# A change to a kernel

A Trainium2 kernel in raw Bass. Each change is traced through the code before it is run; then its result is given, and at the end why.

## The inputs

From the reference program:

~~~python
kernel_name = 'mk_flamingo_gated_d1_seqx_r4_fb8cf6'
~~~

The reference program's inputs, by name, type and shape:

~~~text
x: float32 [16, 256, 512]
ctx_2048: float32 [16, 256, 512]
g_xattn: float32 [1]
g_ffn: float32 [1]
L0_xattn_ssm_kernel: float32 [32, 512]
L0_xattn_D: float32 [32]
L0_ffn_conv_w: float32 [512, 2]
L0_ffn_Wq: float32 [512, 256]
L0_ffn_Wk: float32 [512, 256]
L0_ffn_Wv: float32 [512, 512]
L0_ffn_Wg: float32 [512, 512]
L0_ffn_router_w: float32 [16, 32, 2]
L0_ffn_Wout: float32 [512, 512]
~~~

## The kernel

This version passes the check below. Parts that the changes do not touch are left out, as marked.

~~~python
from contextlib import ExitStack
import numpy as np
import concourse.bass as bass
from concourse import mybir
ALU = mybir.AluOpType
ACT = mybir.ActivationFunctionType
F32 = mybir.dt.float32
F32R = mybir.dt.float32r
AX_X = mybir.AxisListType.X
P = 128
EPS = 1e-5
C_ID, C_MASK, C_RANK, C_COS, C_SIN, C_COLS = 0, 128, 256, 384, 400, 416
C_ANTI, C_CENTRE, C_IND, C_END = 416, 544, 672, 676
def view(ap, dims):
    return bass.AP(tensor=ap.tensor, offset=ap.offset, ap=[ap.ap[0]] + dims)
def can_wait(value):
    return not isinstance(value, int) or value > 0
def flamingo_gated_layer(nc, x, ctx_t, g_xattn, g_ffn, ssm_kernel, ssm_D, conv_w, Wq, Wk, Wv_t, Wg,
                         router_w, Wout, consts, out):
    NB, ROWS, L = x.shape
    HD = NB // 2
    NH = ROWS // HD
    CH = L // P
    RH, HDV, RATIO = router_w.shape
    DK = Wq.shape[1]
    HDK = DK // RH
    DV = RH * HDV
    NROT = HD // 2
    PAIRS = RH // 2
    FULL = NROT * HD * NB
    HALF = HD // 2 * NB
    EXT = (HD + NROT) * NB
    ROW = HD * NB
# ... lines 34 to 36 left out
    PROJ = G0 + DV
    xg = x.rearrange("b (h j) l -> h j b l", j=HD)
    og = out.rearrange("b (h j) l -> h j b l", j=HD)
    taps_dram = nc.dram_tensor("taps_dram", (NH, 2, P + L), F32, kind="Internal")
    with ExitStack() as stack:
        def sb(name, *free):
            return stack.enter_context(nc.sbuf_tensor(name, [P, *free], F32))
        def parts(name, *free):
            return [stack.enter_context(nc.sbuf_tensor(f"{name}_{k}", [P, *free], F32R)) for k in ("high", "low")]
        def setup_sb(name, *free):
            return setup.enter_context(nc.sbuf_tensor(name, [P, *free], F32))
        def sem(name):
            return stack.enter_context(nc.semaphore(name))
        const = sb("const", C_COLS)
# ... lines 51 to 68 left out
        kv_pair = stack.enter_context(nc.sbuf_tensor("kv_pair", [P, 2, 2, CH, FULL + HALF], F32R))
        kv_p = [kv_pair[:, k, :, :, :] for k in range(2)]
        y_last = sb("y_last", CH, HALF)
        toep = stack.enter_context(nc.sbuf_tensor("toep", [P, 2, 2, L], F32R))
        z_terms = sb("z_terms", CH, 8 * ROW)
# ... lines 74 to 76 left out
        ve2 = sb("ve2", 1)
        rstd2 = sb("rstd2", 1)
        nmu2 = sb("nmu2", 1)
        nmr2 = sb("nmr2", 1)
        z = sb("z", L)
        ad = sb("ad", RH)
        u = sb("u", RH)
        sel = sb("sel", 2, RH, RATIO)
        th = sb("th", RH)
        th1 = sb("th1", RH)
        rth1 = sb("rth1", RH)
        ratio = sb("ratio", RH)
        eps_w = sb("eps_w", RH)
        o_var = sb("o_var", RH)
        o_ve = sb("o_ve", RH)
        o_rstd = sb("o_rstd", RH)
        setup = ExitStack()
        taps = setup_sb("taps", P + L)
        taps_p = setup.enter_context(nc.sbuf_tensor("taps_p", [P, 2, P + L], F32R))
# ... lines 96 to 105 left out
        anti = z_terms[:, CH - 1, L:L + P]
        d_first = z_terms[:, CH - 1, L + P:L + P + 1]
        y_raw = sb("y_raw", CH, P)
        z_sum = y_raw
        yT_p = parts("yT", CH, P)
        qk_sb = sb("qk_sb", 2 * RH, HDK)
        rot_a = sb("rot_a", 2 * RH, HDK)
        rot_b = sb("rot_b", 2 * RH, HDK)
        v_sb = sb("v_sb", DV)
        gate_sb = sb("gate_sb", DV)
        qke = sb("qke", 2 * RH, RATIO * HDK)
        qeT = sb("qeT", CH, P)
        keT = sb("keT", CH, P)
        out_sb = sb("out_sb", 2, L)
        gated = sb("gated", DV)
        oT = sb("oT", CH, P)
        o_sq = sb("o_sq", RH, HDV)
        gatedT_p = parts("gatedT", CH, P)
        att = sb("att", CH, CH, P)
        bank = [stack.enter_context(nc.psum_tensor(f"bank{i}", [P, 512], F32)) for i in range(8)]
        ident = const[:, C_ID:C_ID + P]
        mask = const[:, C_MASK:C_MASK + P]
        rank = const[:, C_RANK:C_RANK + P]
# ... lines 129 to 134 left out
        taps_d, taps_high, taps_ready, gates_ready = (
            sem("taps_d"), sem("taps_high"), sem("taps_ready"), sem("gates_ready"))
# ... lines 137 to 144 left out
        gatedT_ps, zT_ps, out_ps, logit_ps, q_ps, v_ps, g_ps, cnt_ps = (
            sem(n) for n in ("gatedT_ps", "zT_ps", "out_ps", "logit_ps", "q_ps", "v_ps", "g_ps", "cnt_ps"))
        conv_ps = [sem(f"conv_ps{i}") for i in range(CH)]
        qeT_ps, keT_ps, qT_ps, xo_ps, oT_ps, o_ps = (
            sem(n) for n in ("qeT_ps", "keT_ps", "qT_ps", "xo_ps", "oT_ps", "o_ps"))
        attn_ps = [sem(f"attn_ps{i}") for i in range(CH)]
        gatedT_high, y_cur, y_ready, th_ready, qk_copied, v_copied, gate_ready = (
            sem(n) for n in ("gatedT_high", "y_cur", "y_ready", "th_ready", "qk_copied", "v_copied", "gate_ready"))
# ... lines 153 to 157 left out
        rot_prod, rot_ready, rstd1_ready, rstd2_ready, o_rstd_ready = (
            sem(n) for n in ("rot_prod", "rot_ready", "rstd1_ready", "rstd2_ready", "o_rstd_ready"))
        kv_ready = [sem(f"kv_ready{i}") for i in range(CH)]
        mul_done = [sem(f"mul_done{i}") for i in range(CH)]
        mask_done = [sem(f"mask_done{i}") for i in range(CH)]
        y_low, gatedT_ready = sem("y_low"), sem("gatedT_ready")
        sum_done = [sem(f"sum_done{i}") for i in range(CH)]
        (mul_last, y_conv, out_ready, ad_ready, u_ready, th1_ready, rth1_ready, ratio_ready, eps_ready,
         qke_ready, bn1_done, mv1_done, ve1_ready, nmr1_ready, qn_ready, x2_ready, bn2_done, mv2_done,
         ve2_ready, nmr2_ready, z_ready, o_summed, o_ve_ready, o_normed, gated_ready) = (
            sem(n) for n in ("mul_last", "y_conv", "out_ready", "ad_ready", "u_ready", "th1_ready", "rth1_ready",
                             "ratio_ready", "eps_ready", "qke_ready", "bn1_done", "mv1_done", "ve1_ready",
                             "nmr1_ready", "qn_ready", "x2_ready", "bn2_done", "mv2_done", "ve2_ready",
                             "nmr2_ready", "z_ready", "o_summed", "o_ve_ready", "o_normed", "gated_ready"))
        FIRST, LAST = -2, NH
        def run(eng, step):
            def peeled(h):
                step(h // 2, h % 2, h % 4, 0 <= h - 1, 0 <= h < NH, 0 <= h + 1 < NH, h + 2 < NH)
            for h in range(FIRST, LAST + 1):
                peeled(h)
        SCORE_BANKS = (2, 4, 5, 3)
        V_BANKS = (4, 5, 6, 3)
        PASSES = ((0, 0), (0, 1), (1, 0))
        block = stack.enter_context(nc.Block())
        @block.sync
        def _(eng):
# ... lines 184 to 193 left out
            eng.dma_start(kx[:, 1, :, :], ctx_t[1]).then_inc(s_kx[1], 16)
            eng.wait_ge(taps_ready, 2)
            eng.dma_start(taps_dram.ap(), taps_p[0:NH, :, :].bitcast(F32)).then_inc(s_taps_out, 16)
            eng.wait_ge(s_taps_out, 16)
            def toeplitz(p, h):
                src = taps_dram.ap()[h, 0, :]
                src = bass.AP(tensor=src.tensor, offset=src.offset + 1, ap=[[1, P], [P + L, 2], [1, L]])
                eng.dma_start(toep[:, p, :, :].bitcast(F32), src).then_inc(s_toep[p], 16)
            def step(t, p, q, tail, back, front, pre):
                h = 2 * t + p
                if pre:
# ... lines 205 to 223 left out
        def _(eng):
            def transpose4(dst, src, last):
                for c in range(CH):
                    ins = nc.tensor.transpose(dst[:, c * P:(c + 1) * P], src(c), ident)
                ins.then_inc(last, 1)
            def transpose_sums(h1):
                for c in range(CH):
                    eng.wait_ge(sum_done[c], h1 + 1)
                    ins = nc.tensor.transpose(bank[2][:, c * P:(c + 1) * P], z_sum[:, c, :], ident)
                ins.then_inc(xo_ps, 1)
            def conv(p, lc, h1):
                for mc in range(lc + 1):
                    if lc == mc:
                        eng.wait_ge(kv_ready[mc], h1 + 1)
                    for i, (a, b) in enumerate(PASSES):
                        ins = nc.tensor.matmul(bank[lc % 2][:, :], toep[:, 1 - p, a, (lc - mc) * P:(lc - mc + 1) * P],
                                               kv_p[b][:, 1 - p, mc, 0:FULL],
                                               start=(mc == 0 and i == 0), stop=(mc == lc and i == len(PASSES) - 1))
                        if mc == lc and i == len(PASSES) - 1:
                            ins.then_inc(conv_ps[lc], 1)
            def conv_last(p, h1):
                eng.wait_ge(kv_ready[CH - 1], h1 + 1)
                both = bank[2][:, :].rearrange("p (k n) -> p k n", k=2)
                for diag in range(CH):
                    taps_block = slice(diag * P, (diag + 1) * P)
                    nc.tensor.matmul(both[:, :, diag * HALF:CH * HALF], toep[:, 1 - p, 0, taps_block],
                                     kv_pair[:, :, 1 - p, 0:CH - diag, FULL:FULL + HALF],
                                     start=(diag == 0), stop=False, skip_group_check=True)
                    ins = nc.tensor.matmul(both[:, 0, diag * HALF:CH * HALF], toep[:, 1 - p, 1, taps_block],
                                           kv_pair[:, 0, 1 - p, 0:CH - diag, FULL:FULL + HALF],
                                           start=False, stop=(diag == CH - 1), skip_group_check=True)
                ins.then_inc(conv_last_ps, 1)
            def project(dst, src_p, w_p, c0, cols, done, low_ready, value, passes=range(len(PASSES))):
                for i in passes:
                    a, b = PASSES[i]
                    if a == 1:
                        eng.wait_ge(low_ready, value)
                    for c in range(CH):
                        ins = nc.tensor.matmul(dst[:, 0:cols], src_p[a][:, c, :], w_p[b][:, c, c0:c0 + cols],
                                               start=(i == 0 and c == 0), stop=(i == len(PASSES) - 1 and c == CH - 1))
                        if i == len(PASSES) - 1 and c == CH - 1:
                            ins.then_inc(done, 1)
            def prepare_logit_weights():
                eng.wait_ge(s_wv, 16)
                eng.wait_ge(router_step, 2)
                n = P // HDV
                for c in range(CH):
                    for d in range(CH):
                        ins = nc.tensor.matmul(bank[7][:, c * RH + d * n:c * RH + (d + 1) * n], wv_t[:, d, c * P:(c + 1) * P],
                                               router_h[:, d, :], start=True, stop=True)
                ins.then_inc(logit_w_ps, 1)
            def prepare_value_weights():
                for c in range(CH):
                    for d in range(CH):
                        ins = nc.tensor.matmul(bank[V_BANKS[c]][:, d * P:(d + 1) * P], wv_t[:, d, c * P:(c + 1) * P],
                                               prep[:, 0:P], start=True, stop=True)
                    ins.then_inc(v_w_ps, 1)
            eng.wait_ge(s_consts, 16)
            def step(t, p, q, tail, back, front, pre):
                h = 2 * t + p
                def attention_output():
                    for r in range(CH):
                        eng.wait_ge(mask_done[r], h)
                    eng.wait_ge(v_copied, h)
                    for c in range(CH):
                        for r in range(CH):
                            i = CH * c + r
                            ins = nc.tensor.matmul(bank[4][r * HDV:(r + 1) * HDV, c * P:(c + 1) * P],
                                                   v_sb[:, i * HDV:(i + 1) * HDV], att[:, r, c, :], start=True, stop=True)
                    ins.then_inc(oT_ps, 1)
                def scores():
                    eng.wait_ge(qeT_sb, h + 1)
                    eng.wait_ge(keT_sb, h + 1)
                    eng.wait_ge(gate_ready, h + 1)
                    if front:
                        eng.wait_ge(x2_ready, h + 2)
# ... lines 300 to 307 left out
                if back:
                    eng.wait_ge(z_ready, h + 1)
                    if can_wait(h):
                        eng.wait_ge(keT_sb, h)
# ... lines 312 to 341 left out
                if back:
# ... lines 343 to 351 left out
                    project(bank[6], yT_p, w_all_p, K0, DK + RH, logit_ps, y_low, h + 1, passes=(0, 1))
                    project(bank[3], yT_p, w_all_p, 0, DK, q_ps, y_low, h + 1, passes=(2,))
                    project(bank[6], yT_p, w_all_p, K0, DK + RH, logit_ps, y_low, h + 1, passes=(2,))
                if front:
                    eng.wait_ge(mul_done[1], h + 2)
                    conv(p, 3, h + 1)
                if back:
                    eng.wait_ge(u_ready, h + 1)
                    eng.wait_ge(qk_copied, h + 1)
                    nc.tensor.matmul(bank[6][:, 0:RH], rank, u[:, :], start=True, stop=True).then_inc(cnt_ps, 1)
                if pre and h != -1:
                    eng.wait_ge(qn_ready, h + 3)
                    if front:
                        eng.wait_ge(mul_last, h + 2)
                    transpose4(bank[2], lambda c: qn[:, c * P:(c + 1) * P], qT_ps)
                if back:
                    if can_wait(h):
                        eng.wait_ge(o_normed, h)
                    project(bank[4], yT_p, w_all_p, V0, DV, v_ps, y_low, h + 1)
                if tail:
                    eng.wait_ge(gated_ready, h)
                    if back:
                        eng.wait_ge(y_conv, h + 1)
                    else:
                        eng.wait_ge(keT_sb, h)
                    transpose4(bank[7], lambda c: gated[:, c * P:(c + 1) * P], gatedT_ps)
                if h == -1:
                    prepare_logit_weights()
# ... lines 380 to 389 left out
                if h == -1:
                    eng.wait_ge(qn_ready, h + 3)
                    transpose4(bank[0], lambda c: qn[:, c * P:(c + 1) * P], qT_ps)
                    prepare_value_weights()
                if back:
                    eng.wait_ge(qke_ready, h + 1)
                    transpose4(bank[3], lambda c: qke[:, 4 * c:4 * c + 4, :], qeT_ps)
                    if tail:
                        eng.wait_ge(gatedT_ready, h)
                    transpose4(bank[7], lambda c: qke[:, RH + 4 * c:RH + 4 * c + 4, :], keT_ps)
                if tail:
                    if h == 1:
                        eng.wait_ge(wout_low, 1)
                    eng.wait_ge(gatedT_high, h)
                    if back:
                        eng.wait_ge(ratio_ready, h + 1)
# ... lines 406 to 412 left out
        def _(eng):
            eng.dma_start(const[:, :], consts[:, 0:C_COLS]).then_inc(s_consts, 16)
            eng.dma_start(prep[:, :], consts[:, C_CENTRE:C_END]).then_inc(s_prep, 16)
            eng.dma_start(router[:, :, :], router_w.rearrange("h v r -> (h v) r").rearrange("(c p) r -> p c r", p=P)
                          ).then_inc(s_prep, 16)
            def round_weights(c0, cols, src, loaded, n, done):
                eng.wait_ge(loaded, 16 * n)
                eng.activation(w_all_p[0][:, :, c0:c0 + cols], src[:, :, :], ACT.Copy).then_inc(done, 1)
            def round_logit_weights():
                eng.wait_ge(logit_w_ps, 1)
                eng.activation(w_all_p[0][:, :, LOG0:V0], bank[7][:, 0:CH * RH].rearrange("p (c n) -> p c n", c=CH), ACT.Copy
                               ).then_inc(logit_high, 1)
            def round_value_weights(c):
                eng.wait_ge(v_w_ps, c + 1)
                eng.activation(w_all_p[0][:, c, V0:G0], bank[V_BANKS[c]][:, :], ACT.Copy).then_inc(v_high, 1)
            def output_weights_high():
                eng.wait_ge(s_wout, 16)
                eng.activation(w_out_p[0][:, :, :], w_out[:, :, :], ACT.Copy).then_inc(wout_high, 1)
            def extend(dst, src, done):
                psum = src[:, :].rearrange("p (c n) -> p c n", c=CH)
                eng.activation(dst[:, :, 0:ROW], psum, ACT.Copy)
                eng.activation(dst[:, :, ROW:EXT], psum[:, :, 0:EXT - ROW], ACT.Copy).then_inc(done, 1)
            def kv_round(p, c, h2):
                eng.wait_ge(kv_made[c], h2 + 1)
                if can_wait(h2 - 1):
                    eng.wait_ge(conv_ps[CH - 1], h2 - 1)
                    eng.wait_ge(conv_last_ps, h2 - 1)
                eng.activation(kv_p[0][:, p, c, :], kv[:, c % 2, :], ACT.Copy).then_inc(kv_high[c], 1)
            def step(t, p, q, tail, back, front, pre):
# ... lines 442 to 465 left out
                if first_step:
                    eng.wait_ge(taps_d, 1)
                    eng.activation(taps_p[0:NH, 0, :], taps[0:NH, :], ACT.Copy).then_inc(taps_high, 1)
                    eng.dma_start(w_qk[:, :, 0:DK], Wq.rearrange("(c p) n -> p c n", p=P)).then_inc(s_wqk, 16)
                    eng.dma_start(w_qk[:, :, DK:2 * DK], Wk.rearrange("(c p) n -> p c n", p=P)).then_inc(s_wqk, 16)
                if back:
                    eng.wait_ge(y_conv, h + 1)
# ... lines 473 to 477 left out
                if tail:
                    eng.wait_ge(o_ps, h)
                    if can_wait(h - 1):
                        eng.wait_ge(o_summed, h - 1)
                    eng.activation(o_sq[:, :, :], bank[4][:, :].rearrange("p (a n) -> p a n", n=HDV), ACT.Square
                                   ).then_inc(o_squared, 1)
                if front:
                    eng.wait_ge(conv_last_ps, h + 2)
                    if can_wait(h + 1):
                        eng.wait_ge(mul_last, h + 1)
                    eng.activation(y_last[:, :, :], bank[2][:, CH * HALF:2 * CH * HALF].rearrange("p (c n) -> p c n", c=CH),
                                   ACT.Copy).then_inc(last_copied, 1)
                if h == 0:
                    round_weights(G0, DV, w_g, s_wg, 1, g_high)
                if back:
                    eng.wait_ge(q_ps, h + 1)
                    if can_wait(h):
                        eng.wait_ge(rot_prod, 3 * h)
                    eng.activation(qk_sb[:, 0:RH, :], bank[3][:, 0:DK].rearrange("p (a n) -> p a n", n=HDK),
                                   ACT.Silu)
                    eng.wait_ge(logit_ps, h + 1)
                    eng.activation(qk_sb[:, RH:2 * RH, :], bank[6][:, 0:DK].rearrange("p (a n) -> p a n", n=HDK),
                                   ACT.Copy).then_inc(qk_copied, 1)
                    if can_wait(h):
                        eng.wait_ge(rth1_ready, h)
                    eng.activation(ad[:, :], bank[6][:, DK:DK + RH], ACT.Abs).then_inc(ad_ready, 1)
                    eng.wait_ge(ad_ready, h + 1)
                    eng.activation(th[:, :], ad[:, :], ACT.Tanh, scale=0.5).then_inc(th_ready, 1)
# ... lines 506 to 543 left out
                if tail:
                    eng.wait_ge(gatedT_ps, h)
                    if can_wait(h - 1):
                        eng.wait_ge(out_ps, h - 1)
                    eng.activation(gatedT_p[0][:, :, :], bank[7][:, :].rearrange("p (c n) -> p c n", c=CH), ACT.Copy
                                   ).then_inc(gatedT_high, 1)
                if back:
                    eng.wait_ge(g_ps, h + 1)
                    if can_wait(h):
                        eng.wait_ge(gated_ready, h)
                    eng.activation(gate_sb[:, :], bank[5][:, :], ACT.Silu).then_inc(gate_ready, 1)
                if pre and h != -1:
                    kv_round(p, 2, h + 2)
                if back:
                    eng.wait_ge(qeT_ps, h + 1)
                    if can_wait(h):
                        for r in range(CH):
                            eng.wait_ge(attn_ps[r], h)
                    eng.activation(qeT[:, :, :], bank[3][:, :].rearrange("p (c n) -> p c n", c=CH), ACT.Copy
                                   ).then_inc(qeT_sb, 1)
                    eng.wait_ge(keT_ps, h + 1)
                    eng.activation(keT[:, :, :], bank[7][:, :].rearrange("p (c n) -> p c n", c=CH), ACT.Copy
                                   ).then_inc(keT_sb, 1)
                if pre and h != -1:
                    kv_round(p, 3, h + 2)
                if front:
                    eng.wait_ge(rstd2_ready, h + 2)
                    eng.activation(nmr2[:, :], nmu2[:, :], ACT.Copy, scale=rstd2[:, 0:1]).then_inc(nmr2_ready, 1)
                    if can_wait(h + 1):
                        eng.wait_ge(zT_ps, h + 1)
                    eng.wait_ge(nmr2_ready, h + 2)
                    eng.activation(z[:, :], x2[:, (q + 1) % 4, :], ACT.Identity, scale=rstd2[:, 0:1], bias=nmr2[:, 0:1]
                                   ).then_inc(z_ready, 1)
                if h == -1:
                    for c in range(CH):
# ... lines 579 to 581 left out
        def _(eng):
            eng.memset(minus_half[:, :], -0.5).then_inc(half_ready, 1)
            eng.wait_ge(half_ready, 1)
            def products(t, p, c, h2):
                if c == 0:
                    eng.wait_ge(s_kx[p], 16 * (t + 2))
                if c >= 2:
                    eng.wait_ge(kv_ready[c - 2], h2 + 1)
                elif can_wait(h2):
                    eng.wait_ge(kv_ready[c + 2], h2)
                eng.tensor_tensor(view(kv[:, c % 2, 0:FULL], [[ROW, NROT], [1, ROW]]),
                                  view(kx[:, p, c, 0:ROW], [[0, NROT], [1, ROW]]),
                                  view(kx[:, p, c, 0:ROW], [[NB, NROT], [1, ROW]]), ALU.mult)
                eng.tensor_tensor(kv[:, c % 2, FULL:FULL + HALF], kx[:, p, c, 0:HALF],
                                  kx[:, p, c, HALF:2 * HALF], ALU.mult).then_inc(kv_made[c], 1)
            def kv_rest(p, c, h2):
                eng.wait_ge(kv_high[c], h2 + 1)
                eng.tensor_tensor(kv_p[1][:, p, c, :], kv[:, c % 2, :], kv_p[0][:, p, c, :].bitcast(F32), ALU.subtract
                                  ).then_inc(kv_ready[c], 1)
            def rsqrt(dst, src, n, ready, value, done):
                eng.wait_ge(ready, value)
                eng.tensor_tensor(dst[:, 0:n], src[:, 0:n], minus_half[:, 0:n], ALU.pow).then_inc(done, 1)
            def step(t, p, q, tail, back, front, pre):
# ... lines 605 to 612 left out
                if pre:
                    kv_rest(p, 0, h + 2)
                    kv_rest(p, 1, h + 2)
                if tail:
                    rsqrt(o_rstd, o_ve, RH, o_ve_ready, h, o_rstd_ready)
                if pre and h >= 0:
                    rsqrt(rstd1, ve1, 1, ve1_ready, h + 3, rstd1_ready)
                if back:
                    eng.wait_ge(qk_copied, h + 1)
                    if can_wait(h):
                        eng.wait_ge(qke_ready, h)
                    else:
                        eng.wait_ge(s_consts, 16)
                    eng.tensor_tensor(rot_a[:, :, :], qk_sb[:, :, :], view(const[:, C_COS:C_COS + 1], [[0, 2 * RH], [1, HDK]]),
                                      ALU.mult).then_inc(rot_prod, 1)
                    hf = HDK // 2
                    for a in range(2):
                        s = const[:, C_SIN + a * hf:C_SIN + a * hf + 1]
                        eng.tensor_tensor(rot_b[:, :, a * hf:(a + 1) * hf], qk_sb[:, :, (1 - a) * hf:(2 - a) * hf],
                                          view(s, [[0, 2 * RH], [1, hf]]), ALU.mult).then_inc(rot_prod, 1)
                    eng.wait_ge(rot_prod, 3 * h + 3)
                    eng.tensor_tensor(rot_a[:, :, :], rot_a[:, :, :], rot_b[:, :, :], ALU.add).then_inc(rot_ready, 1)
                if pre:
                    products(t, p, 2, h + 2)
                    products(t, p, 3, h + 2)
                if front:
                    rsqrt(rstd2, ve2, 1, ve2_ready, h + 2, rstd2_ready)
                if pre:
                    if h != -2:
                        kv_rest(p, 2, h + 2)
                        kv_rest(p, 3, h + 2)
            run(eng, step)
        @block.vector
        def _(eng):
            def split_taps_high():
                eng.wait_ge(s_taps_in, 32)
                eng.tensor_tensor(taps[0:NH, P:P + 1], taps[0:NH, P:P + 1], d_tap[0:NH, :], ALU.add).then_inc(taps_d, 1)
                eng.memset(u[:, :], 0.0).then_inc(taps_ready, 1)
            def split_taps_low():
                eng.wait_ge(taps_high, 1)
                eng.tensor_tensor(taps_p[0:NH, 1, :], taps[0:NH, :], taps_p[0:NH, 0, :].bitcast(F32), ALU.subtract
                                  ).then_inc(taps_ready, 1)
            def first_toeplitz():
                eng.wait_ge(s_raw, 48)
                eng.scalar_tensor_tensor(out=toep_raw[:, 0:P], in0=anti, scalar=d_first, in1=toep_raw[:, 0:P],
                                         op0=ALU.mult, op1=ALU.add).then_inc(raw_d, 1)
            def first_toeplitz_low():
                eng.wait_ge(raw_d, 1)
                eng.wait_ge(toep_high, 1)
                eng.tensor_tensor(toep[:, 0, 1, :], toep_raw, toep[:, 0, 0, :].bitcast(F32), ALU.subtract).then_inc(toep_first, 1)
            def first_rest(c):
                eng.wait_ge(kv_high[c], 1)
                eng.tensor_tensor(kv_p[1][:, 0, c, :], kv[:, c % 2, :], kv_p[0][:, 0, c, :].bitcast(F32), ALU.subtract
                                  ).then_inc(kv_ready[c], 1)
            def router_columns():
                eng.wait_ge(s_prep, 32)
                eng.tensor_tensor(router_d[:, :], router[:, :, 1], router[:, :, 0], ALU.subtract).then_inc(router_step, 1)
                eng.wait_ge(router_step, 1)
                n = P // HDV
                eng.tensor_tensor(router_h[:, :, :], view(prep[:, P:P + 1], [[0, CH], [1, n]]),
                                  view(router_d[:, 0:1], [[1, CH], [0, n]]), ALU.mult).then_inc(router_step, 1)
            def weights_low(c0, cols, src, high, done):
                eng.wait_ge(high, 1)
                eng.tensor_tensor(w_all_p[1][:, :, c0:c0 + cols], src[:, :, :],
                                  w_all_p[0][:, :, c0:c0 + cols].bitcast(F32), ALU.subtract).then_inc(done, 1)
            def logit_weights_low():
                eng.wait_ge(logit_high, 1)
                eng.tensor_tensor(w_all_p[1][:, :, LOG0:V0], bank[7][:, 0:CH * RH].rearrange("p (c n) -> p c n", c=CH),
                                  w_all_p[0][:, :, LOG0:V0].bitcast(F32), ALU.subtract).then_inc(logit_low, 1)
            def value_weights_low(c):
                eng.wait_ge(v_high, c + 1)
                eng.tensor_tensor(w_all_p[1][:, c, V0:G0], bank[V_BANKS[c]][:, :], w_all_p[0][:, c, V0:G0].bitcast(F32),
                                  ALU.subtract).then_inc(v_low, 1)
            def output_weights_low():
                eng.wait_ge(wout_high, 1)
                eng.tensor_tensor(w_out_p[1][:, :, :], w_out[:, :, :], w_out_p[0][:, :, :].bitcast(F32), ALU.subtract
                                  ).then_inc(wout_low, 1)
            def multiply(p, lc, h1):
                eng.wait_ge(conv_ps[lc], h1 + 1)
                if lc == 0:
                    eng.wait_ge(qx_ready, h1 + 1)
                    if can_wait(h1):
                        eng.wait_ge(sum_done[CH - 1], h1)
                q = qx[:, 1 - p, lc, 0:1]
                y = bank[lc % 2]
                eng.tensor_tensor(view(z_terms[:, lc, 0:1], [[ROW, NROT], [1, ROW]]),
                                  view(y[:, 0:1], [[ROW, NROT], [1, ROW]]),
                                  view(q, [[NB, NROT], [1, ROW]]), ALU.mult)
                first = 4 * ROW + NB
                eng.tensor_tensor(view(z_terms[:, lc, first:first + 1], [[ROW + NB, NROT - 1], [1, ROW]]),
                                  view(y[:, ROW:ROW + 1], [[ROW, NROT - 1], [1, ROW]]),
                                  view(q, [[0, NROT - 1], [1, ROW]]), ALU.mult).then_inc(mul_done[lc], 1)
            def sum_terms(c, h1):
                eng.wait_ge(mul_last, h1 + 1)
                eng.wait_ge(mul_done[c], h1 + 1)
                if can_wait(h1):
                    eng.wait_ge(xo_ps, h1)
                eng.tensor_reduce(z_sum[:, c, :], view(z_terms[:, c, 0:1], [[1, ROW], [ROW, 2 * NROT]]), AX_X, ALU.add
                                  ).then_inc(sum_done[c], 1)
            def mask_scores(r):
                eng.tensor_tensor(att[:, r, :, :], bank[SCORE_BANKS[r]][:, :].rearrange("p (c n) -> p c n", c=CH),
                                  view(mask[:, 0:1], [[0, CH], [1, P]]), ALU.mult).then_inc(mask_done[r], 1)
            def expand():
                eng.tensor_tensor(view(qke[:, 0, 0:1], [[RATIO * HDK, 2 * RH], [HDK, RATIO], [1, HDK]]),
                                  view(rot_a[:, 0, 0:1], [[HDK, 2 * RH], [0, RATIO], [1, HDK]]),
                                  view(sel[:, 0, 0, 0:1], [[RATIO, 2 * RH], [1, RATIO], [0, HDK]]),
                                  ALU.mult).then_inc(qke_ready, 1)
            def multiply_last(p, h1):
                eng.wait_ge(conv_last_ps, h1 + 1)
                both = bank[2][:, :].rearrange("p (k c n) -> p k c n", k=2, c=CH)
                eng.wait_ge(last_copied, h1 + 1)
                eng.tensor_tensor(y_last[:, :, :], both[:, 0, :, :], y_last[:, :, :], ALU.add).then_inc(last_added, 1)
                eng.wait_ge(last_added, h1 + 1)
                y = view(y_last[:, 0, 0:1], [[HALF, CH], [NB, 4], [1, NB]])
                q = qx[:, 1 - p, 0, :]
                a, b = 4 * ROW, 7 * ROW + HALF
                eng.tensor_tensor(view(z_terms[:, 0, a:a + 1], [[8 * ROW, CH], [ROW + NB, 4], [1, NB]]), y,
                                  view(q[:, HALF:HALF + 1], [[EXT, CH], [NB, 4], [1, NB]]), ALU.mult)
                eng.tensor_tensor(view(z_terms[:, 0, b:b + 1], [[8 * ROW, CH], [NB, 4], [1, NB]]), y,
                                  view(q[:, 0:1], [[EXT, CH], [NB, 4], [1, NB]]), ALU.mult).then_inc(mul_last, 1)
            def norm_x(t, p, h):
                eng.wait_ge(s_x[p], 16 * (t + 2))
                eng.bn_stats(stats1[:, :], x_in[:, p, :]).then_inc(bn1_done, 1)
                eng.wait_ge(bn1_done, h + 3)
                eng.memset(held[:, :], 0.0)
                eng.bn_aggr(mv1[:, :], stats1[:, :]).then_inc(mv1_done, 1)
                eng.wait_ge(mv1_done, h + 3)
                if can_wait(h + 2):
                    eng.wait_ge(qn_ready, h + 2)
                eng.tensor_scalar(nmu1[:, :], mv1[:, 0:1], -1.0, None, ALU.mult)
                eng.tensor_scalar(ve1[:, :], mv1[:, 1:2], EPS, None, ALU.add).then_inc(ve1_ready, 1)
            def step(t, p, q, tail, back, front, pre):
                h = 2 * t + p
# ... lines 746 to 765 left out
                if back:
                    eng.wait_ge(y_high, h + 1)
                    eng.wait_ge(y_ready, h + 1)
                    eng.tensor_tensor(yT_p[1][:, :, :], y_raw[:, :, :], yT_p[0][:, :, :].bitcast(F32), ALU.subtract
                                      ).then_inc(y_low, 1)
                if tail:
                    eng.wait_ge(o_squared, h)
                    eng.tensor_reduce(o_var[:, :], o_sq[:, :, :], AX_X, ALU.add).then_inc(o_summed, 1)
                    eng.wait_ge(o_summed, h)
                    eng.wait_ge(eps_ready, h)
                    eng.scalar_tensor_tensor(out=o_ve[:, :], in0=o_var[:, :], scalar=1.0 / HDV, in1=eps_w[:, :],
                                             op0=ALU.mult, op1=ALU.add).then_inc(o_ve_ready, 1)
                if pre and h != -1:
                    norm_x(t, p, h)
                if h == -2:
                    first_toeplitz()
                    split_taps_high()
                    first_toeplitz_low()
                    split_taps_low()
# ... lines 785 to 787 left out
                    multiply_last(p, h + 1)
                if back:
                    eng.wait_ge(ad_ready, h + 1)
                    if can_wait(h):
                        eng.wait_ge(cnt_ps, h)
                        eng.wait_ge(qke_ready, h)
                    d = view(bank[6][:, DK:DK + 1], [[0, 2], [1, RH]])
                    eng.tensor_scalar(sel[:, :, :, 0], d, 0.0, None, ALU.is_le)
                    eng.tensor_scalar(sel[:, :, :, 1], d, 0.0, None, ALU.is_gt)
                    eng.tensor_scalar(u[:, :], bank[6][:, DK:DK + RH], 0.0, 0.5, ALU.is_gt, ALU.subtract).then_inc(u_ready, 1)
                if h == 0:
                    weights_low(G0, DV, w_g, g_high, g_low)
                if front:
                    sum_terms(0, h + 1)
                    sum_terms(1, h + 1)
                if tail:
                    eng.wait_ge(o_rstd_ready, h)
                    if can_wait(h - 1):
                        eng.wait_ge(gatedT_ps, h - 1)
                    eng.tensor_tensor(gated[:, :].rearrange("p (a n) -> p a n", n=HDV),
                                      bank[4][:, :].rearrange("p (a n) -> p a n", n=HDV),
                                      view(o_rstd[:, 0:1], [[1, RH], [0, HDV]]), ALU.mult).then_inc(o_normed, 1)
                    eng.wait_ge(o_normed, h)
                    eng.wait_ge(gate_ready, h)
                    eng.tensor_tensor(gated[:, :], gated[:, :], gate_sb[:, :], ALU.mult).then_inc(gated_ready, 1)
                if back:
                    eng.wait_ge(th1_ready, h + 1)
                    eng.reciprocal(rth1[:, :], th1[:, :]).then_inc(rth1_ready, 1)
                if front:
                    multiply(p, 3, h + 1)
                    sum_terms(2, h + 1)
# ... lines 819 to 821 left out
                    eng.wait_ge(g_low, 1)
                if back:
                    eng.wait_ge(rot_ready, h + 1)
                    if can_wait(h):
                        eng.wait_ge(keT_ps, h)
                        eng.wait_ge(qeT_ps, h)
                    expand()
                if back:
                    eng.wait_ge(cnt_ps, h + 1)
                    eng.wait_ge(rth1_ready, h + 1)
                    eng.tensor_tensor(ratio[:, :], rth1[:, :], bank[6][:, 0:RH], ALU.mult).then_inc(ratio_ready, 1)
                if tail:
                    eng.wait_ge(gatedT_high, h)
                    eng.tensor_tensor(gatedT_p[1][:, :, :], bank[7][:, :].rearrange("p (c n) -> p c n", c=CH),
                                      gatedT_p[0][:, :, :].bitcast(F32), ALU.subtract).then_inc(gatedT_ready, 1)
                if setup_step:
                    logit_weights_low()
                if front:
# ... lines 840 to 842 left out
                    eng.scalar_tensor_tensor(out=x2[:, (q + 1) % 4, :], in0=bank[2][:, :], scalar=gates[:, 0:1],
                                             in1=x_in[:, 1 - p, :], op0=ALU.mult, op1=ALU.add).then_inc(x2_ready, 1)
                    eng.wait_ge(x2_ready, h + 2)
                    eng.bn_stats(stats2[:, :], x2[:, (q + 1) % 4, :]).then_inc(bn2_done, 1)
# ... lines 847 to 850 left out
                    if can_wait(h + 1):
                        eng.wait_ge(z_ready, h + 1)
                    eng.tensor_scalar(nmu2[:, :], mv2[:, 0:1], -1.0, None, ALU.mult)
                    eng.tensor_scalar(ve2[:, :], mv2[:, 1:2], EPS, None, ALU.add).then_inc(ve2_ready, 1)
                if back:
                    eng.wait_ge(ratio_ready, h + 1)
                    eng.scalar_tensor_tensor(out=eps_w[:, :], in0=ratio[:, :], scalar=4 * EPS, in1=ratio[:, :],
                                             op0=ALU.mult, op1=ALU.mult).then_inc(eps_ready, 1)
                if setup_step:
                    weights_low(0, 2 * DK, w_qk, qk_high, qk_low)
# ... lines 861 to 865 left out
                if tail:
# ... lines 867 to 869 left out
                    eng.scalar_tensor_tensor(out=out_sb[:, 1 - p, :], in0=bank[6][:, :], scalar=gates[:, 1:2],
                                             in1=x2[:, (q - 1) % 4, :], op0=ALU.mult, op1=ALU.add).then_inc(out_ready, 1)
                if back:
                    for r in range(CH):
# ... lines 874 to 878 left out
def shape_constants(NB, HDK, HDV):
    p = np.arange(P)
    pos = p % NB
    same = (p[:, None] // NB == p[None, :] // NB) & (pos[:, None] <= pos[None, :])
    inv = (np.float32(1.0) / np.float32(10000.0) ** (np.arange(0, HDK, 2, dtype=np.float32) / np.float32(HDK)))
    f = pos[:, None].astype(np.float32) * inv[None, :].astype(np.float32)
    cos, sin = np.cos(f), np.sin(f)
    rank = same + np.diag(pos + 1.0)
    heads = p[:, None] // HDV == np.arange(P // HDV)[None, :]
    centre = np.eye(P) - heads @ heads.T / HDV
    parts = [np.eye(P), same * HDK ** -0.5, rank, cos, cos, -sin, sin, np.eye(P)[:, ::-1], centre, heads]
    return np.concatenate([a.astype(np.float32) for a in parts], axis=1)
_NAMES = ["x", "ctx_2048", "g_xattn", "g_ffn", "L0_xattn_ssm_kernel", "L0_xattn_D", "L0_ffn_conv_w", "L0_ffn_Wq",
          "L0_ffn_Wk", "L0_ffn_Wv", "L0_ffn_Wg", "L0_ffn_router_w", "L0_ffn_Wout"]
def context_columns(ctx, HD, NH):
    NB, ROWS, L = ctx.shape
    a = ctx.reshape(NB, NH, HD, L // P, P)[..., ::-1].transpose(1, 4, 3, 2, 0)
    a = np.concatenate([a, a[:, :, :, :HD // 2]], axis=3)
    return np.ascontiguousarray(a.reshape(NH, P, L // P, (HD + HD // 2) * NB))
def kernel(**inputs):
    import concourse.bacc as _bacc
# ... lines 900 to 902 left out
    for name in _NAMES:
# ... lines 904 to 912 left out
        args.append(nc.dram_tensor(f"in_{name}", a.shape, mybir.dt.from_np(a.dtype), kind="ExternalInput").ap())
# ... lines 914 to 916 left out
    args.append(nc.dram_tensor("shape_consts", c.shape, F32, kind="ExternalInput").ap())
    args.append(nc.dram_tensor("out_x", inputs["x"].shape, F32, kind="ExternalOutput").ap())
# ... lines 919 to 922 left out
~~~

## The check

Each version is built for the chip and then run in the instruction-level simulator with its race detector on. The run must end, and the outputs must be finite and agree with the reference within bounds. A version can fail by a data race, a semaphore race, a deadlock, NaN or inf, wrong values, a read of memory that it has not written, or a refusal by the build. The simulator fills memory that was never written with NaN and refuses most reads of bytes that still belong to an earlier tile. The race detector takes semaphore waits and drains, with what follows from them, as order. Queue order serves between TensorE's matmuls and transposes, except in the row-tile case below; on another engine it does not order a compute instruction's write after an earlier compute instruction's read, whatever the distance. It also counts as data races, when nothing orders them, two engines on one PSUM bank and 32-partition quadrant, reads included; two matmuls from different row tiles of one tiling mode into one bank and quadrant; and two Pool instructions in which different Q7 cores both read or both write the same 16 partitions, the cores being counted from each operand's start partition. A wait on an engine's compute instruction covers its earlier compute instructions. Most reads of SBUF or PSUM bytes last written under another tensor's name are refused, padding included.

## Change 1, to the kernel above

~~~diff
--- before.py
+++ after.py
@@ -7,6 +7,7 @@
 F32 = mybir.dt.float32
 F32R = mybir.dt.float32r
 AX_X = mybir.AxisListType.X
+AX_XY = mybir.AxisListType.XY
 P = 128
 EPS = 1e-5
 C_ID, C_MASK, C_RANK, C_COS, C_SIN, C_COLS = 0, 128, 256, 384, 400, 416
@@ -80,8 +81,7 @@
         nmr2 = sb("nmr2", 1)
         z = sb("z", L)
         ad = sb("ad", RH)
-        u = sb("u", RH)
-        sel = sb("sel", 2, RH, RATIO)
+        u = sb("u", 2, RH)
         th = sb("th", RH)
         th1 = sb("th1", RH)
         rth1 = sb("rth1", RH)
@@ -113,7 +113,7 @@
         rot_b = sb("rot_b", 2 * RH, HDK)
         v_sb = sb("v_sb", DV)
         gate_sb = sb("gate_sb", DV)
-        qke = sb("qke", 2 * RH, RATIO * HDK)
+        qke = sb("qke", 2 * RH, HDK, RATIO)
         qeT = sb("qeT", CH, P)
         keT = sb("keT", CH, P)
         out_sb = sb("out_sb", 2, L)
@@ -164,11 +164,11 @@
         sum_done = [sem(f"sum_done{i}") for i in range(CH)]
         (mul_last, y_conv, out_ready, ad_ready, u_ready, th1_ready, rth1_ready, ratio_ready, eps_ready,
          qke_ready, bn1_done, mv1_done, ve1_ready, nmr1_ready, qn_ready, x2_ready, bn2_done, mv2_done,
-         ve2_ready, nmr2_ready, z_ready, o_summed, o_ve_ready, o_normed, gated_ready) = (
+         ve2_ready, nmr2_ready, z_ready, o_summed, o_ve_ready, o_gated, gated_ready) = (
             sem(n) for n in ("mul_last", "y_conv", "out_ready", "ad_ready", "u_ready", "th1_ready", "rth1_ready",
                              "ratio_ready", "eps_ready", "qke_ready", "bn1_done", "mv1_done", "ve1_ready",
                              "nmr1_ready", "qn_ready", "x2_ready", "bn2_done", "mv2_done", "ve2_ready",
-                             "nmr2_ready", "z_ready", "o_summed", "o_ve_ready", "o_normed", "gated_ready"))
+                             "nmr2_ready", "z_ready", "o_summed", "o_ve_ready", "o_gated", "gated_ready"))
         FIRST, LAST = -2, NH
         def run(eng, step):
             def peeled(h):
@@ -358,7 +358,7 @@
                 if back:
                     eng.wait_ge(u_ready, h + 1)
                     eng.wait_ge(qk_copied, h + 1)
-                    nc.tensor.matmul(bank[6][:, 0:RH], rank, u[:, :], start=True, stop=True).then_inc(cnt_ps, 1)
+                    nc.tensor.matmul(bank[6][:, 0:RH], rank, u[:, 0, :], start=True, stop=True).then_inc(cnt_ps, 1)
                 if pre and h != -1:
                     eng.wait_ge(qn_ready, h + 3)
                     if front:
@@ -366,7 +366,7 @@
                     transpose4(bank[2], lambda c: qn[:, c * P:(c + 1) * P], qT_ps)
                 if back:
                     if can_wait(h):
-                        eng.wait_ge(o_normed, h)
+                        eng.wait_ge(o_gated, h)
                     project(bank[4], yT_p, w_all_p, V0, DV, v_ps, y_low, h + 1)
                 if tail:
                     eng.wait_ge(gated_ready, h)
@@ -393,10 +393,10 @@
                     prepare_value_weights()
                 if back:
                     eng.wait_ge(qke_ready, h + 1)
-                    transpose4(bank[3], lambda c: qke[:, 4 * c:4 * c + 4, :], qeT_ps)
+                    transpose4(bank[3], lambda c: qke[:, 4 * c:4 * c + 4, :, :], qeT_ps)
                     if tail:
                         eng.wait_ge(gatedT_ready, h)
-                    transpose4(bank[7], lambda c: qke[:, RH + 4 * c:RH + 4 * c + 4, :], keT_ps)
+                    transpose4(bank[7], lambda c: qke[:, RH + 4 * c:RH + 4 * c + 4, :, :], keT_ps)
                 if tail:
                     if h == 1:
                         eng.wait_ge(wout_low, 1)
@@ -492,7 +492,7 @@
                 if back:
                     eng.wait_ge(q_ps, h + 1)
                     if can_wait(h):
-                        eng.wait_ge(rot_prod, 3 * h)
+                        eng.wait_ge(rot_prod, 2 * h)
                     eng.activation(qk_sb[:, 0:RH, :], bank[3][:, 0:DK].rearrange("p (a n) -> p a n", n=HDK),
                                    ACT.Silu)
                     eng.wait_ge(logit_ps, h + 1)
@@ -620,18 +620,21 @@
                 if back:
                     eng.wait_ge(qk_copied, h + 1)
                     if can_wait(h):
-                        eng.wait_ge(qke_ready, h)
+                        eng.wait_ge(rot_ready, h)
                     else:
                         eng.wait_ge(s_consts, 16)
                     eng.tensor_tensor(rot_a[:, :, :], qk_sb[:, :, :], view(const[:, C_COS:C_COS + 1], [[0, 2 * RH], [1, HDK]]),
                                       ALU.mult).then_inc(rot_prod, 1)
                     hf = HDK // 2
-                    for a in range(2):
-                        s = const[:, C_SIN + a * hf:C_SIN + a * hf + 1]
-                        eng.tensor_tensor(rot_b[:, :, a * hf:(a + 1) * hf], qk_sb[:, :, (1 - a) * hf:(2 - a) * hf],
-                                          view(s, [[0, 2 * RH], [1, hf]]), ALU.mult).then_inc(rot_prod, 1)
-                    eng.wait_ge(rot_prod, 3 * h + 3)
-                    eng.tensor_tensor(rot_a[:, :, :], rot_a[:, :, :], rot_b[:, :, :], ALU.add).then_inc(rot_ready, 1)
+                    sin = const[:, C_SIN:C_SIN + 1]
+                    eng.tensor_tensor(view(rot_b[:, 0, 0:1], [[HDK, 2 * RH], [hf, 2], [1, hf]]),
+                                      view(qk_sb[:, 0, hf:hf + 1], [[HDK, 2 * RH], [-hf, 2], [1, hf]]),
+                                      view(sin, [[0, 2 * RH], [hf, 2], [1, hf]]), ALU.mult).then_inc(rot_prod, 1)
+                    eng.wait_ge(rot_prod, 2 * h + 2)
+                    if can_wait(h):
+                        eng.wait_ge(keT_ps, h)
+                        eng.wait_ge(qeT_ps, h)
+                    eng.tensor_tensor(qke[:, :, :, 0], rot_a[:, :, :], rot_b[:, :, :], ALU.add).then_inc(rot_ready, 1)
                 if pre:
                     products(t, p, 2, h + 2)
                     products(t, p, 3, h + 2)
@@ -647,7 +650,7 @@
             def split_taps_high():
                 eng.wait_ge(s_taps_in, 32)
                 eng.tensor_tensor(taps[0:NH, P:P + 1], taps[0:NH, P:P + 1], d_tap[0:NH, :], ALU.add).then_inc(taps_d, 1)
-                eng.memset(u[:, :], 0.0).then_inc(taps_ready, 1)
+                eng.memset(u[:, :, :], 0.0).then_inc(taps_ready, 1)
             def split_taps_low():
                 eng.wait_ge(taps_high, 1)
                 eng.tensor_tensor(taps_p[0:NH, 1, :], taps[0:NH, :], taps_p[0:NH, 0, :].bitcast(F32), ALU.subtract
@@ -695,11 +698,11 @@
                         eng.wait_ge(sum_done[CH - 1], h1)
                 q = qx[:, 1 - p, lc, 0:1]
                 y = bank[lc % 2]
-                eng.tensor_tensor(view(z_terms[:, lc, 0:1], [[ROW, NROT], [1, ROW]]),
+                eng.tensor_tensor(view(z_terms[:, lc, 0:1], [[2 * ROW, NROT], [2, ROW]]),
                                   view(y[:, 0:1], [[ROW, NROT], [1, ROW]]),
                                   view(q, [[NB, NROT], [1, ROW]]), ALU.mult)
-                first = 4 * ROW + NB
-                eng.tensor_tensor(view(z_terms[:, lc, first:first + 1], [[ROW + NB, NROT - 1], [1, ROW]]),
+                first = 2 * NB + 1
+                eng.tensor_tensor(view(z_terms[:, lc, first:first + 1], [[2 * (ROW + NB), NROT - 1], [2, ROW]]),
                                   view(y[:, ROW:ROW + 1], [[ROW, NROT - 1], [1, ROW]]),
                                   view(q, [[0, NROT - 1], [1, ROW]]), ALU.mult).then_inc(mul_done[lc], 1)
             def sum_terms(c, h1):
@@ -707,16 +710,15 @@
                 eng.wait_ge(mul_done[c], h1 + 1)
                 if can_wait(h1):
                     eng.wait_ge(xo_ps, h1)
-                eng.tensor_reduce(z_sum[:, c, :], view(z_terms[:, c, 0:1], [[1, ROW], [ROW, 2 * NROT]]), AX_X, ALU.add
+                eng.tensor_reduce(z_sum[:, c, :], view(z_terms[:, c, 0:1], [[2, ROW], [2 * ROW, NROT], [1, 2]]), AX_XY, ALU.add
                                   ).then_inc(sum_done[c], 1)
             def mask_scores(r):
                 eng.tensor_tensor(att[:, r, :, :], bank[SCORE_BANKS[r]][:, :].rearrange("p (c n) -> p c n", c=CH),
                                   view(mask[:, 0:1], [[0, CH], [1, P]]), ALU.mult).then_inc(mask_done[r], 1)
-            def expand():
-                eng.tensor_tensor(view(qke[:, 0, 0:1], [[RATIO * HDK, 2 * RH], [HDK, RATIO], [1, HDK]]),
-                                  view(rot_a[:, 0, 0:1], [[HDK, 2 * RH], [0, RATIO], [1, HDK]]),
-                                  view(sel[:, 0, 0, 0:1], [[RATIO, 2 * RH], [1, RATIO], [0, HDK]]),
-                                  ALU.mult).then_inc(qke_ready, 1)
+            def signed_copy():
+                eng.scalar_tensor_tensor(out=qke[:, :, :, 1], in0=qke[:, :, :, 0], scalar=2.0,
+                                         in1=view(u[:, 0, 0:1], [[1, 2 * RH], [0, HDK]]), op0=ALU.mult, op1=ALU.mult
+                                         ).then_inc(qke_ready, 1)
             def multiply_last(p, h1):
                 eng.wait_ge(conv_last_ps, h1 + 1)
                 both = bank[2][:, :].rearrange("p (k c n) -> p k c n", k=2, c=CH)
@@ -725,10 +727,10 @@
                 eng.wait_ge(last_added, h1 + 1)
                 y = view(y_last[:, 0, 0:1], [[HALF, CH], [NB, 4], [1, NB]])
                 q = qx[:, 1 - p, 0, :]
-                a, b = 4 * ROW, 7 * ROW + HALF
-                eng.tensor_tensor(view(z_terms[:, 0, a:a + 1], [[8 * ROW, CH], [ROW + NB, 4], [1, NB]]), y,
+                a, b = 1, 2 * (3 * ROW + HALF) + 1
+                eng.tensor_tensor(view(z_terms[:, 0, a:a + 1], [[8 * ROW, CH], [2 * (ROW + NB), 4], [2, NB]]), y,
                                   view(q[:, HALF:HALF + 1], [[EXT, CH], [NB, 4], [1, NB]]), ALU.mult)
-                eng.tensor_tensor(view(z_terms[:, 0, b:b + 1], [[8 * ROW, CH], [NB, 4], [1, NB]]), y,
+                eng.tensor_tensor(view(z_terms[:, 0, b:b + 1], [[8 * ROW, CH], [2 * NB, 4], [2, NB]]), y,
                                   view(q[:, 0:1], [[EXT, CH], [NB, 4], [1, NB]]), ALU.mult).then_inc(mul_last, 1)
             def norm_x(t, p, h):
                 eng.wait_ge(s_x[p], 16 * (t + 2))
@@ -775,6 +777,10 @@
                     eng.wait_ge(eps_ready, h)
                     eng.scalar_tensor_tensor(out=o_ve[:, :], in0=o_var[:, :], scalar=1.0 / HDV, in1=eps_w[:, :],
                                              op0=ALU.mult, op1=ALU.add).then_inc(o_ve_ready, 1)
+                    eng.wait_ge(gate_ready, h)
+                    if can_wait(h - 1):
+                        eng.wait_ge(gatedT_ps, h - 1)
+                    eng.tensor_tensor(gated[:, :], bank[4][:, :], gate_sb[:, :], ALU.mult).then_inc(o_gated, 1)
                 if pre and h != -1:
                     norm_x(t, p, h)
                 if h == -2:
@@ -791,25 +797,18 @@
                     if can_wait(h):
                         eng.wait_ge(cnt_ps, h)
                         eng.wait_ge(qke_ready, h)
-                    d = view(bank[6][:, DK:DK + 1], [[0, 2], [1, RH]])
-                    eng.tensor_scalar(sel[:, :, :, 0], d, 0.0, None, ALU.is_le)
-                    eng.tensor_scalar(sel[:, :, :, 1], d, 0.0, None, ALU.is_gt)
-                    eng.tensor_scalar(u[:, :], bank[6][:, DK:DK + RH], 0.0, 0.5, ALU.is_gt, ALU.subtract).then_inc(u_ready, 1)
+                    eng.tensor_scalar(u[:, :, :], view(bank[6][:, DK:DK + 1], [[0, 2], [1, RH]]), 0.0, 0.5, ALU.is_gt, ALU.subtract).then_inc(u_ready, 1)
                 if h == 0:
                     weights_low(G0, DV, w_g, g_high, g_low)
+                if tail:
+                    eng.wait_ge(o_rstd_ready, h)
+                    eng.wait_ge(o_gated, h)
+                    eng.tensor_tensor(gated[:, :].rearrange("p (a n) -> p a n", n=HDV),
+                                      gated[:, :].rearrange("p (a n) -> p a n", n=HDV),
+                                      view(o_rstd[:, 0:1], [[1, RH], [0, HDV]]), ALU.mult).then_inc(gated_ready, 1)
                 if front:
                     sum_terms(0, h + 1)
                     sum_terms(1, h + 1)
-                if tail:
-                    eng.wait_ge(o_rstd_ready, h)
-                    if can_wait(h - 1):
-                        eng.wait_ge(gatedT_ps, h - 1)
-                    eng.tensor_tensor(gated[:, :].rearrange("p (a n) -> p a n", n=HDV),
-                                      bank[4][:, :].rearrange("p (a n) -> p a n", n=HDV),
-                                      view(o_rstd[:, 0:1], [[1, RH], [0, HDV]]), ALU.mult).then_inc(o_normed, 1)
-                    eng.wait_ge(o_normed, h)
-                    eng.wait_ge(gate_ready, h)
-                    eng.tensor_tensor(gated[:, :], gated[:, :], gate_sb[:, :], ALU.mult).then_inc(gated_ready, 1)
                 if back:
                     eng.wait_ge(th1_ready, h + 1)
                     eng.reciprocal(rth1[:, :], th1[:, :]).then_inc(rth1_ready, 1)
@@ -825,7 +824,8 @@
                     if can_wait(h):
                         eng.wait_ge(keT_ps, h)
                         eng.wait_ge(qeT_ps, h)
-                    expand()
+                    eng.wait_ge(u_ready, h + 1)
+                    signed_copy()
                 if back:
                     eng.wait_ge(cnt_ps, h + 1)
                     eng.wait_ge(rth1_ready, h + 1)
@@ -886,7 +886,7 @@
     rank = same + np.diag(pos + 1.0)
     heads = p[:, None] // HDV == np.arange(P // HDV)[None, :]
     centre = np.eye(P) - heads @ heads.T / HDV
-    parts = [np.eye(P), same * HDK ** -0.5, rank, cos, cos, -sin, sin, np.eye(P)[:, ::-1], centre, heads]
+    parts = [np.eye(P), same * HDK ** -0.5 / 2, rank, cos, cos, -sin, sin, np.eye(P)[:, ::-1], centre, heads]
     return np.concatenate([a.astype(np.float32) for a in parts], axis=1)
 _NAMES = ["x", "ctx_2048", "g_xattn", "g_ffn", "L0_xattn_ssm_kernel", "L0_xattn_D", "L0_ffn_conv_w", "L0_ffn_Wq",
           "L0_ffn_Wk", "L0_ffn_Wv", "L0_ffn_Wg", "L0_ffn_router_w", "L0_ffn_Wout"]
~~~

### Trace

1. Hunks in order.
 - `AX_XY` is added.
 - `u` becomes `[2, RH]` and `sel` goes.
 - `qke` becomes `[2*RH, HDK, RATIO]`.
 - Semaphore `o_normed` becomes `o_gated`.
 - The rank matmul reads `u[:, 0, :]`, and the transposes take four-dim slices of `qke`.
 - ACT waits `rot_prod` at `2 * h`.
 - Pool swaps its `qke_ready` wait for `rot_ready`, merges the two sine products, and writes its sum into `qke[:, :, :, 0]`.
 - The memset covers the larger `u`.
 - `multiply`, `sum_terms` and `multiply_last` interleave `z_terms`.
 - `expand` becomes `signed_copy` on DVE.
 - The gate multiply moves early and the rstd multiply moves before `sum_terms`.
 - One `tensor_scalar` writes both halves of `u`.
 - The mask constant is halved.

2. Sizes. A 512-column bank and `CH` = 4 give L = 512. `z_sum` has P = 128 columns, so ROW = 128. FULL = 512 gives NROT = 4, hence HD = 8, NB = 16, HALF = 64. Four heads of `qke` fill 128 columns; with the 16 cosine columns HDK = 16, RATIO = 2, RH = 16, DK = 256, DV = 512.

3. Does the interleaved `z_terms` cover all 1024 columns of a chunk? Even columns: `[[2 * ROW, NROT], [2, ROW]]` gives 0, 2, ..., 1022. Odd columns as 2m+1: the three rows start at m = 16, 160, 304, each 128 long, so 16..143, 160..287, 304..431. `multiply_last` from a = 1 gives m = 0..15, 144..159, 288..303, 432..447; b = 2·(384+64)+1 gives m = 448..511. The set is whole and disjoint. The reduce `[[2, ROW], [2 * ROW, NROT], [1, 2]]` over XY sums m, m+128, m+256, m+384 from both parities, as the old eight-row sum did. `sum_terms` still waits `mul_last` and `mul_done[c]`. No NaN is read.

4. `anti` and `d_first` lie in chunk 3 of `z_terms`, and `multiply_last` now reaches its lower half. Its wait on `conv_last_ps` follows matmuls that use `toep`, after the first Toeplitz steps. The wait list of the PE on `toep_first` is partly left out; the printed lines show no new fault.

5. Is the selection arithmetic right? Copy 0 is x, copy 1 is 2·x·u = ±x since `u` is ±0.5. The score is q·k(1 + s_i s_j): twice q·k on a match, zero otherwise up to rounding. `same * HDK ** -0.5 / 2` removes the two. Both transposes use the same (HDK, RATIO) order, so the contraction is unchanged.

6. `u` is written as `[2, 16]` from `bank[6][:, DK:DK + 1]` with step 0, then 1; only one PSUM input. The view `[[1, 2 * RH], [0, HDK]]` reads all 32 entries. Overwrite at h = 1 waits `cnt_ps` ≥ 1 and `qke_ready` ≥ 1, covering both earlier readers. Step closes.

7. Merged sine product: start hf = 8, step -8 gives offsets 8 and 0, matching `(1 - a) * hf`; sine offsets 0 and 8 match. Nothing leaves the tensor's row. The Trainium skill reports a backward step measured on VectorE SBUF reads; it does not say for GpSimd. `rot_prod` counts two per head: h = 0 waits 2, h = 1 waits 4. ACT's overwrite of `qk_sb` at h = 1 waits 2, both reads of head 0. `rot_ready` ≥ h before rewriting `rot_a` covers the add that read it.

8. `qke` between heads: Pool at h = 1 waits `keT_ps` ≥ 1 and `qeT_ps` ≥ 1, so both transposes of head 0 are over; those followed `qke_ready`, so DVE's read of copy 0 is over too. `signed_copy` waits `rot_ready` ≥ h + 1. PE's keT of step h - 1 needs only work of that step or earlier in the printed lines, Pool's `rot_ready` included, so Pool waiting on it in step h closes no cycle there.

9. Gate path at h = 1: `o_squared` ≥ 1 follows ACT's read of bank 4 and `o_ps`; `gate_ready` ≥ 1 came at the end of step 0. `gated` = bank 4 · gate, `o_gated` = 1, then PE's value projection into bank 4 waits `o_gated` ≥ 1. The in-place rstd multiply waits `o_gated` and `o_rstd_ready`. ACT's rewrite of `gate_sb` waits `gated_ready`. Each access is ordered. `sum_terms` now stands behind `o_rstd_ready`; Pool reaches that after `kv_rest` 0 and 1, whose ACT rounds are left out.

10. Who writes `qke` first, and over what bytes? Formerly DVE, in `expand()`. Now Pool writes copy 0 at h = 0. `qke` is allocated after the setup tensors (`setup = ExitStack()`, `taps`, `taps_p`, then left-out lines), and staging weights such as `w_g` are still read at h = 0: ACT `round_weights(G0, DV, w_g, s_wg, 1, g_high)` and DVE `weights_low(G0, DV, w_g, g_high, g_low)`.

11. Does a wait keep `qke`'s write after those reads? Just before the old `expand()` DVE runs `eng.wait_ge(g_low, 1)`, a wait on its own `weights_low`. DVE consumes no low gate weights, so its use is to hold a DVE overwrite behind the `w_g` read, and the next DVE writes there are `expand()` into `qke`, then `ratio`, which is allocated before `setup`. The setup declarations are left out, so the address overlap is inferred. A sum supports it: from the region's start, `y_raw` 512 floats, `yT` 1024, `qk_sb`, `rot_a`, `rot_b`, `v_sb`, `gate_sb` 512 each, so `qke` spans floats 4096..5119; `taps` and `taps_p` take 1920, and 2048-float weight stages come after.

12. Pool at h = 0, in program order: `kv_rest` 0 and 1 (ACT's `kv_high`), `ve1_ready` ≥ 3, `qk_copied` ≥ 1, `s_consts`, `rot_prod` ≥ 2, then the add into `qke`. `can_wait(0)` is false, so `keT_ps` and `qeT_ps` are skipped. `qk_copied` covers ACT's read of `w_g`, issued earlier. It does not cover DVE's: `weights_low` comes after DVE's `ad_ready` ≥ 1 wait, and ACT raises `ad_ready` after `qk_copied`. The later `g_low` wait now protects only `signed_copy`. Pool's write and DVE's 2048-element read are concurrent and unordered.

13. Weighing. Semaphore counts, arithmetic and coverage hold. The fault met first is Pool's early write of `qke[:, :, :, 0]` at h = 0 against DVE's read of `w_g` in the reused setup space, once guarded by `g_low` on DVE. The overlap rests on inference, but the self-wait has little other use. The expected failure is a data race.

Verdict before the run: it fails with a data race (chance of passing: 24 in 100).

### Result

The version passed the check. It also gave the right result on a Trainium2 chip.

## Why change 1 passed

A near version failed with a data race:

~~~text
RaceCondition: Single-core race (core 0)
READ(u) without proper synchronization with prior op WRITE(u) which is DVE instruction #1472, but this READ is only synchronized with DVE instructions through #1471.
Prior Instruction I-13976 : DVE TensorScalarPtr wait:S[qke_ready]>=31 out=[dt.float32@u_set:[[32, 128], [1, 32]]] in=[dt.float32@bank6_set+256:[[512, 128], [0, 2], [1, 16]], 0, 0.5] op0=AluOpType.is_gt reverse0=False op1=AluOpType.subtract reverse1=False apply_transpose=False is_tensor_scalar_addr=False is_scalar_tensor_tensor=False is_tensor_tensor_scan=False negate_second_output=False  update:S[u_ready]++1
[cut]
~~~

From that version to this one:

~~~diff
--- before.py
+++ after.py
@@ -825,4 +825,5 @@
                         eng.wait_ge(keT_ps, h)
                         eng.wait_ge(qeT_ps, h)
+                    eng.wait_ge(u_ready, h + 1)
                     signed_copy()
                 if back:
~~~

The place that could most easily break is the read of `u` in `signed_copy()`. DVE writes `u` with `tensor_scalar(...).then_inc(u_ready, 1)` and later reads it as `in1`. The checker takes waits as order, and the Trainium skill's VectorE page says a same-engine read-after-write is not made safe by the pipeline drain. `eng.wait_ge(u_ready, h + 1)` supplies the order.

The near version lacks only that line. Its message names the pair: the `is_gt` write #1472, and a read of `u` synchronized only through #1471. The write's `S[qke_ready]>=31` puts it at h = 31, probably the last head, so `front` is false and the `multiply` and `sum_terms` calls, with their waits, drop out. `rot_ready` comes from Pool work gated by `qk_copied`, not by `u`; `cnt_ps` at h + 1 is waited for only after the copy.

In the kernel before the change, `expand()` read `sel`. With `tail`, the DVE wait `eng.wait_ge(o_normed, h)` was on a product issued after the `sel` writes and so covered them. The change moves the first product, now `o_gated`, ahead of the `u` write, so that cover is gone and the new line replaces it.

The trace in hindsight. Steps 11 and 12 went wrong, and the verdict of step 13 rests on them. The two steps placed `w_g` on the bytes of `qke` from unseen declarations, and step 11 argued that the `g_low` wait must guard `expand()`. That does not follow. Later DVE writes include `mask_scores` into `att`, and ACT's writes of `qeT` and `keT` follow `qke_ready`, hence that wait too, so printed code left several other buffers it could guard. The passing run's detector reported no such race.

Step 6 closed `u` after checking its shapes and, for order, only its overwrite behind `cnt_ps` and `qke_ready`. It never asked what orders the DVE read after the DVE write. Step 8 named `rot_ready` for `signed_copy` and passed over the added `u_ready` line; no step noticed that the `o_normed` wait that covered `sel` had gone. Step 7 holds; the backward step measured on VectorE was one whole row, not 8 elements.

To carry over. When a multiply with its wait is moved earlier on an engine, check which other same-engine reads that wait was covering, especially in the last trip where optional work drops out. An address overlap guessed from the purpose of one wait needs the other buffers that wait could guard ruled out.
